# Pacing of the cached-row gathers behind the previous fresh-row gathers on the GpSimd queue of the attention phase

A Trainium2 kernel in raw Bass, reviewed for correctness before it was run.

## The reference

~~~python
import numpy as np
import jax
import jax.numpy as jnp
def _softmax(x, axis=-1):
    return jax.nn.softmax(x, axis=axis)
def _gelu(x):
    return jax.nn.gelu(x, approximate=True)
def _silu(x):
    return jax.nn.silu(x)
def _sigmoid(x):
    return jax.nn.sigmoid(x)
def _layernorm(x, axis=-1, eps=1e-05):
    m = jnp.mean(x, axis=axis, keepdims=True)
    v = jnp.var(x, axis=axis, keepdims=True)
    return (x - m) / jnp.sqrt(v + eps)
def _scatter_add(tgt, idx, src, axis=0):
    return tgt.at[idx].add(src)
def _segment_sum(src, seg, n):
    return jax.ops.segment_sum(src, seg, n)
kernel_name = 'mk_cond_resid_d4_seqx_r4_e2dbf8'
def setup_inputs(seed: int=0):
    np.random.seed(seed)
    _w = jnp.asarray
    def _rec_inputs():
        import jax
        import jax.numpy as jnp
        _rk = jax.random.key(seed)
        x = -7.109e-05 + 0.9999 * jax.random.normal(jax.random.fold_in(_rk, 1), (64, 64, 512), jnp.float32)
        _lenS = 64 - jax.random.randint(jax.random.fold_in(_rk, 7), (64,), 0, max(1, 64 // 4) + 1, jnp.int32)
        _lenS2 = 64 - jax.random.randint(jax.random.fold_in(_rk, 8), (64,), 0, max(1, 64 // 4) + 1, jnp.int32)
        itok_B_1_198 = jax.random.randint(jax.random.fold_in(_rk, 11), (64,), 1, 199, jnp.int32)
        itok_Bx257_0_4111 = jax.random.randint(jax.random.fold_in(_rk, 12), (64, 257), 0, 1028, jnp.int32)
        itok_B_37_3939 = jax.random.randint(jax.random.fold_in(_rk, 13), (64,), 37, 985, jnp.int32)
        itok_B_0_15 = jax.random.randint(jax.random.fold_in(_rk, 14), (64,), 0, 16, jnp.int32)
        itok_B_0_6 = jax.random.randint(jax.random.fold_in(_rk, 15), (64,), 0, 7, jnp.int32)
        return (x, itok_B_1_198, itok_Bx257_0_4111, itok_B_37_3939, itok_B_0_15, itok_B_0_6)
    x, itok_B_1_198, itok_Bx257_0_4111, itok_B_37_3939, itok_B_0_15, itok_B_0_6 = _rec_inputs()
    def _L0_cond_setup():
        import jax, jax.numpy as jnp
        import numpy as np
        B, C, T = (128, 64, 512)
        S, D = (200, 64)
        key = jax.random.key(seed)
        k1, k2, k3 = jax.random.split(key, 3)
        x = jax.random.normal(k1, (B, C, T), dtype=jnp.float32)
        conditions = jax.random.randint(k2, (B,), 0, S, dtype=jnp.int64)
        weights = jax.random.normal(k3, (S, C, D), dtype=jnp.float32) / jnp.sqrt(jnp.float32(C))
        return {'x': x, 'conditions': conditions, 'weights': weights}
    _L0_cond_all = _L0_cond_setup()
    _L0_cond_in = {k: v for k, v in _L0_cond_all.items() if k in ('weights',)}
    del _L0_cond_all
    def _L1_cond_setup():
        import jax, jax.numpy as jnp
        import numpy as np
        H, G, HD = (8, 4, 64)
        GSZ = H // G
        BLOCK = 16
        WINDOW = 256
        SCALE = 256.0 ** (-0.5)
        EPS = 1e-06
        THETA = 10000.0
        B, T, D = (16, 4, 512)
        NBLK = 257
        def _rms(x, scale):
            var = jnp.mean(x * x, axis=-1, keepdims=True)
            return x * jax.lax.rsqrt(var + EPS) * (1.0 + scale)
        def _rope(x, pos):
            half = HD // 2
            inv = 1.0 / THETA ** (jnp.arange(half, dtype=jnp.float32) / half)
            ang = pos[:, :, None].astype(jnp.float32) * inv
            cos = jnp.cos(ang)[:, None, :, :]
            sin = jnp.sin(ang)[:, None, :, :]
            x1, x2 = (x[..., :half], x[..., half:])
            return jnp.concatenate([x1 * cos - x2 * sin, x2 * cos + x1 * sin], axis=-1)
        key = jax.random.key(seed)
        ks = jax.random.split(key, 10)
        inv_d = 1.0 / np.sqrt(D)
        return {'x': jax.random.normal(ks[0], (B, T, D), jnp.float32), 'Wq': jax.random.normal(ks[1], (H * HD, D), jnp.float32) * inv_d, 'Wk': jax.random.normal(ks[2], (G * HD, D), jnp.float32) * inv_d, 'Wv': jax.random.normal(ks[3], (G * HD, D), jnp.float32) * inv_d, 'Wo': jax.random.normal(ks[4], (D, H * HD), jnp.float32) * inv_d, 'q_norm_scale': jax.random.normal(ks[5], (HD,), jnp.float32) * 0.02, 'k_norm_scale': jax.random.normal(ks[6], (HD,), jnp.float32) * 0.02, 'k_blocks': jax.random.normal(ks[7], (B * NBLK, G, BLOCK, HD), jnp.float32), 'v_blocks': jax.random.normal(ks[8], (B * NBLK, G, BLOCK, HD), jnp.float32), 'block_tables': jnp.arange(B * NBLK, dtype=jnp.int32).reshape(B, NBLK), 'kv_lens': jax.random.randint(ks[9], (B,), 0, 1024, dtype=jnp.int32)}
    _L1_cond_all = _L1_cond_setup()
    _L1_cond_in = {k: v for k, v in _L1_cond_all.items() if k in ('Wq', 'Wk', 'Wv', 'Wo', 'q_norm_scale', 'k_norm_scale', 'k_blocks', 'v_blocks')}
    del _L1_cond_all
    def _L2_cond_setup():
        import jax, jax.numpy as jnp
        import numpy as np
        key = jax.random.key(seed)
        k1, k2, k3, k4 = jax.random.split(key, 4)
        B, S, IN, OUT, E = (64, 64, 512, 512, 16)
        bound = 1.0 / np.sqrt(IN)
        x = jax.random.normal(k1, (B, S, IN), dtype=jnp.float32)
        idx = jax.random.randint(k2, (B,), 0, E, dtype=jnp.int64)
        W = jax.random.uniform(k3, (E, IN, OUT), dtype=jnp.float32, minval=-bound, maxval=bound)
        b = jnp.full((E, OUT), 0.1, dtype=jnp.float32)
        return {'x': x, 'id': idx, 'W': W, 'b': b}
    _L2_cond_all = _L2_cond_setup()
    _L2_cond_in = {k: v for k, v in _L2_cond_all.items() if k in ('W', 'b')}
    del _L2_cond_all
    def _L3_cond_setup():
        import jax, jax.numpy as jnp
        import numpy as np
        B, T, D_IN, D_OUT = (16, 512, 512, 512)
        N_ADAPTERS, RANK = (8, 16)
        key = jax.random.key(seed)
        k_x, k_w, k_a, k_b, k_s, k_idx = jax.random.split(key, 6)
        x = jax.random.normal(k_x, (B, T, D_IN), dtype=jnp.float32)
        W = jax.random.normal(k_w, (D_OUT, D_IN), dtype=jnp.float32) * (1.0 / np.sqrt(D_IN))
        A = jax.random.normal(k_a, (N_ADAPTERS, RANK, D_IN), dtype=jnp.float32) * 0.02
        Bm = jax.random.normal(k_b, (N_ADAPTERS, D_OUT, RANK), dtype=jnp.float32) * 0.02
        scalings = jnp.ones((N_ADAPTERS,), dtype=jnp.float32)
        adapter_idx = jax.random.randint(k_idx, (B,), 0, N_ADAPTERS, dtype=jnp.int32)
        return {'x': x, 'W': W, 'A': A, 'Bm': Bm, 'scalings': scalings, 'adapter_idx': adapter_idx}
    _L3_cond_all = _L3_cond_setup()
    _L3_cond_in = {k: v for k, v in _L3_cond_all.items() if k in ('W', 'A', 'Bm', 'scalings')}
    del _L3_cond_all
    return {'x': x, 'itok_B_1_198': itok_B_1_198, 'itok_Bx257_0_4111': itok_Bx257_0_4111, 'itok_B_37_3939': itok_B_37_3939, 'itok_B_0_15': itok_B_0_15, 'itok_B_0_6': itok_B_0_6, 'L0_cond_weights': _L0_cond_in['weights'], 'L1_cond_Wq': _L1_cond_in['Wq'], 'L1_cond_Wk': _L1_cond_in['Wk'], 'L1_cond_Wv': _L1_cond_in['Wv'], 'L1_cond_Wo': _L1_cond_in['Wo'], 'L1_cond_q_norm_scale': _L1_cond_in['q_norm_scale'], 'L1_cond_k_norm_scale': _L1_cond_in['k_norm_scale'], 'L1_cond_k_blocks': _L1_cond_in['k_blocks'], 'L1_cond_v_blocks': _L1_cond_in['v_blocks'], 'L2_cond_W': _L2_cond_in['W'], 'L2_cond_b': _L2_cond_in['b'], 'L3_cond_W': _L3_cond_in['W'], 'L3_cond_A': _L3_cond_in['A'], 'L3_cond_Bm': _L3_cond_in['Bm'], 'L3_cond_scalings': _L3_cond_in['scalings']}
def reference(x, itok_B_1_198, itok_Bx257_0_4111, itok_B_37_3939, itok_B_0_15, itok_B_0_6, L0_cond_weights, L1_cond_Wq, L1_cond_Wk, L1_cond_Wv, L1_cond_Wo, L1_cond_q_norm_scale, L1_cond_k_norm_scale, L1_cond_k_blocks, L1_cond_v_blocks, L2_cond_W, L2_cond_b, L3_cond_W, L3_cond_A, L3_cond_Bm, L3_cond_scalings):
    import jax
    import jax.numpy as jnp
    def _L0_cond_ref(x, conditions, weights):
        import jax, jax.numpy as jnp
        import numpy as np
        B, C, T = (128, 64, 512)
        S, D = (200, 64)
        w = weights[conditions]
        return jnp.einsum('bct,bcd->bdt', x, w)
    def _L1_cond_ref(x, Wq, Wk, Wv, Wo, q_norm_scale, k_norm_scale, k_blocks, v_blocks, block_tables, kv_lens):
        import jax, jax.numpy as jnp
        import numpy as np
        H, G, HD = (8, 4, 64)
        GSZ = H // G
        BLOCK = 16
        WINDOW = 256
        SCALE = 256.0 ** (-0.5)
        EPS = 1e-06
        THETA = 10000.0
        B, T, D = (16, 4, 512)
        NBLK = 257
        def _rms(x, scale):
            var = jnp.mean(x * x, axis=-1, keepdims=True)
            return x * jax.lax.rsqrt(var + EPS) * (1.0 + scale)
        def _rope(x, pos):
            half = HD // 2
            inv = 1.0 / THETA ** (jnp.arange(half, dtype=jnp.float32) / half)
            ang = pos[:, :, None].astype(jnp.float32) * inv
            cos = jnp.cos(ang)[:, None, :, :]
            sin = jnp.sin(ang)[:, None, :, :]
            x1, x2 = (x[..., :half], x[..., half:])
            return jnp.concatenate([x1 * cos - x2 * sin, x2 * cos + x1 * sin], axis=-1)
        Bx, Tx, _ = x.shape
        q = jnp.einsum('btd,od->bto', x, Wq).reshape(Bx, Tx, H, HD).transpose(0, 2, 1, 3)
        k = jnp.einsum('btd,od->bto', x, Wk).reshape(Bx, Tx, G, HD).transpose(0, 2, 1, 3)
        v = jnp.einsum('btd,od->bto', x, Wv).reshape(Bx, Tx, G, HD).transpose(0, 2, 1, 3)
        q = _rms(q, q_norm_scale)
        k = _rms(k, k_norm_scale)
        pos = kv_lens[:, None] + jnp.arange(Tx, dtype=jnp.int32)
        q = _rope(q, pos)
        k = _rope(k, pos)
        slot = pos // BLOCK
        off = pos % BLOCK
        blk = jnp.take_along_axis(block_tables, slot, axis=1)
        k_blocks = k_blocks.at[blk, :, off, :].set(k.transpose(0, 2, 1, 3))
        v_blocks = v_blocks.at[blk, :, off, :].set(v.transpose(0, 2, 1, 3))
        k_all = k_blocks[block_tables].transpose(0, 2, 1, 3, 4).reshape(Bx, G, -1, HD)
        v_all = v_blocks[block_tables].transpose(0, 2, 1, 3, 4).reshape(Bx, G, -1, HD)
        S = k_all.shape[2]
        qg = q.reshape(Bx, G, GSZ, Tx, HD)
        scores = jnp.einsum('bghtd,bgsd->bghts', qg, k_all) * SCALE
        kpos = jnp.arange(S, dtype=jnp.int32)
        allowed = (kpos[None, None, :] <= pos[:, :, None]) & (kpos[None, None, :] > pos[:, :, None] - WINDOW)
        scores = jnp.where(allowed[:, None, None, :, :], scores, -jnp.inf)
        p = jax.nn.softmax(scores, axis=-1)
        o = jnp.einsum('bghts,bgsd->bghtd', p, v_all).reshape(Bx, H, Tx, HD)
        o = o.transpose(0, 2, 1, 3).reshape(Bx, Tx, H * HD)
        return jnp.einsum('bto,do->btd', o, Wo)
    def _L2_cond_ref(x, id, W, b):
        import jax, jax.numpy as jnp
        import numpy as np
        Wg = W[id]
        bg = b[id]
        out = jnp.einsum('bsi,bio->bso', x, Wg) + bg[:, None, :]
        return out
    def _L3_cond_ref(x, W, A, Bm, scalings, adapter_idx):
        import jax, jax.numpy as jnp
        import numpy as np
        B, T, D_IN, D_OUT = (16, 512, 512, 512)
        N_ADAPTERS, RANK = (8, 16)
        H = jnp.einsum('btd,od->bto', x, W)
        A_b = A[adapter_idx]
        B_b = Bm[adapter_idx]
        s_b = scalings[adapter_idx]
        xa = jnp.einsum('btd,brd->btr', x, A_b)
        delta = jnp.einsum('btr,bor->bto', xa, B_b)
        delta = jax.lax.stop_gradient(delta * s_b[:, None, None])
        return H + delta
    x = x + _L0_cond_ref(x, itok_B_1_198, L0_cond_weights)
    x = x + _L1_cond_ref(x, L1_cond_Wq, L1_cond_Wk, L1_cond_Wv, L1_cond_Wo, L1_cond_q_norm_scale, L1_cond_k_norm_scale, L1_cond_k_blocks, L1_cond_v_blocks, itok_Bx257_0_4111, itok_B_37_3939)
    x = x + _L2_cond_ref(x, itok_B_0_15, L2_cond_W, L2_cond_b)
    x = x + _L3_cond_ref(x, L3_cond_W, L3_cond_A, L3_cond_Bm, L3_cond_scalings, itok_B_0_6)
    return x
_drawn_inputs = setup_inputs
def setup_inputs(seed=0):
    import zlib
    import numpy as np
    out = dict(_drawn_inputs(seed))
    spreads = {'L2_cond_b': (0.10000000149011612, 0.6), 'L3_cond_scalings': (1.0, 0.6)}
    factors = {'L1_cond_Wk': 13.451,
     'L1_cond_q_norm_scale': 8.0,
     'L1_cond_k_norm_scale': 64.0,
     'L1_cond_k_blocks': 2.838,
     'L1_cond_Wv': 2.685}
    for name, (base, spread) in spreads.items():
        noise = np.random.default_rng([zlib.crc32(name.encode()), seed]).standard_normal(out[name].shape)
        drawn = base * np.exp(spread * noise) if base else spread * noise
        out[name] = jnp.asarray(drawn.astype(out[name].dtype))
    for name, factor in factors.items():
        out[name] = (out[name] * factor).astype(out[name].dtype)
    return out
~~~

## The kernel before

This version passed the check below.

Parts that the change does not touch are left out, as marked.

~~~python
from contextlib import ExitStack
import concourse.bass as bass
from concourse import mybir
F32 = mybir.dt.float32
I32 = mybir.dt.int32
F32R = mybir.dt.float32r
BF16 = mybir.dt.bfloat16
ALU = mybir.AluOpType
ACT = mybir.ActivationFunctionType
AXX = mybir.AxisListType.X
NB, T, D = 64, 64, 512
PAIRS = NB // 2
P = 128
KC = D // P
H, G, HD = 8, 4, 64
GP = G // 2
BLOCK, NBLK, NPOOL = 16, 257, 4112
WINDOW = 256
SCALE = 256.0 ** -0.5
EPS = 1e-6
SLOTS = 21
SPAN = SLOTS * BLOCK
CH = SPAN // 3
NCH = 3
WSLOTS = 5
NW = NB * WSLOTS
SLOT_MAX = NBLK - SLOTS
RUNS, WRUNS = NBLK - SLOTS + 1, NBLK - WSLOTS + 1
MSPLIT = 512 // (2 * BLOCK)
A_MAX = (NBLK * BLOCK - T) - BLOCK * SLOT_MAX
MASKW = SPAN + A_MAX
BIG = float(1 << 17)
NEG = -1e30
KVW = 2 * G * HD
E, NA, RANK, S0 = 16, 8, 16, 200
BD_CLEARED = 3
IDENT_MADE = 5
N_CONST = 19
SPLACE = NB * SLOTS // 3
SPER = SLOTS // 3
SHIFTW = CH + (SPER - 1) * BLOCK
EARLY = 8
PI = 3.141592653589793
C1, C2 = 6.28125, 0.0019353071795864769
MAGIC = 12582912.0
class Pair:
    def __init__(self, i, par):
        self.i, self.par, self.n = i, par, i * 2 + par
    def move(self, by):
        return Pair(self.i + (self.par + by) // 2, (self.par + by) % 2)
def at(tile, per_tile, i):
    return tile * per_tile + (i + 1)
# ... lines 53 to 65 left out
def build(nc, t, out):
    ctx = ExitStack()
    with ctx:
        def sb(name, shape, dt=F32):
            return ctx.enter_context(nc.sbuf_tensor(name, shape, dt))
        def sem(name):
            return ctx.enter_context(nc.semaphore(name))
        bank = [ctx.enter_context(nc.psum_tensor(f"bank{i}", [P, 512], F32)) for i in range(8)]
        x1_d = nc.dram_tensor("x1_scratch", [PAIRS, P, D], F32).ap()
        qt_d = nc.dram_tensor("qt_scratch", [PAIRS, P, D], F32).ap()
        kv_d = nc.dram_tensor("kv_scratch", [NB * T, KVW], F32).ap()
        tab_d = nc.dram_tensor("tab_scratch", [NB, SLOTS], F32).ap()
        tabw_d = nc.dram_tensor("tabw_scratch", [NB, WSLOTS], F32).ap()
# ... lines 79 to 93 left out
        KVE = sb("KVE", [CH, 2 * NCH * KVW])
        idxs_e = sb("idxs_e", [CH, 2, 2 * NCH], I32)
        QT = sb("QT", [P, 2, KC, T])
        NWO = KC * D
# ... lines 98 to 105 left out
        s_posin = sem("positions_in")
        s_pass_pool = sem("pool_passed")
        s_pass_dve = sem("dve_passed")
        s_prep = sem("prep_step")
# ... lines 110 to 157 left out
        with pa:
            def sa(name, shape, dt=F32):
                return pa.enter_context(nc.sbuf_tensor(name, shape, dt))
# ... lines 161 to 165 left out
            X = sa("X", [P, D])
            X1 = sa("X1", [P, D])
            XTH = sa("XTH", [P, KC, P], F32R)
            XTL = sa("XTL", [P, KC, P], F32R)
            QK = sa("QK", [P, H + G, HD])
            SQ = sa("SQ", [P, H + G, HD])
            RT = sa("RT", [P, H + G, HD])
            SW = sa("SW", [P, H + G, HD])
            KVR = sa("KVR", [P, KVW])
            QR = sa("QR", [P, H, HD])
# ... lines 176 to 237 left out
            N_SMALL = 7
            block = pa.enter_context(nc.Block())
            def bodies(eng, body, between={}):
                cuts = sorted({1, PAIRS - 3, PAIRS - 2, PAIRS - 1, PAIRS} | set(between))
                begin = 0
                for cut in cuts:
                    if cut + 1 - begin <= 2:
                        for p in range(begin, cut + 1):
                            body(p)
                    else:
                        with eng.Fori(begin, cut + 1) as p:
                            body(p)
# ... lines 250 to 259 left out
            RTL, SWL = (X1[:, i * G * HD:(i + 1) * G * HD].rearrange("p (g d) -> p g d", g=G) for i in range(2))
            def is_last(p):
                return isinstance(p, int) and p == PAIRS - 1
            PREP = {}
            @block.vector
            def _(dve):
# ... lines 266 to 418 left out
                R = 5
# ... lines 420 to 545 left out
            def _(sp):
# ... lines 547 to 579 left out
                def body(p):
# ... lines 581 to 589 left out
                    if has_pair(p - 1):
                        if is_last(p - 1):
                            sp.wait_ge(s_krl, 1)
                        else:
                            sp.wait_ge(s_kr, at(p - 1, 1, 0))
                        sp.wait_ge(s_ve, at(p - 1, 1, 0))
                        rows = X if is_last(p - 1) else KVR
                        sp.dma_start(kvd_v[bass.ds(p - 1, 1)], rows[:, :]).then_inc(s_kvo, 16)
                    if is_last(p - 1):
# ... lines 599 to 629 left out
            @block.gpsimd
            def _(pool):
                made = [0]
                def make(ins):
                    made[0] += 1
                    ins.then_inc(s_const, 1)
                    pool.wait_ge(s_const, made[0])
                def counting(tile, step, base, up):
                    make(nc.gpsimd.iota(tile, pattern=[[step, tile.shape[1]]], base=base, channel_multiplier=up))
# ... lines 639 to 664 left out
                def body(p):
# ... lines 666 to 668 left out
                    g = nc.gpsimd
                    pool.wait_ge(s_rope, at(p, 5, 3))
                    g.tensor_tensor(RT[:, :, 0:hh], RT[:, :, 0:hh], SW[:, :, hh:HD], ALU.add).then_inc(s_rsum, 1)
                    pool.wait_ge(s_rsum, at(p, 1, 0))
                    g.tensor_tensor(RT[:, :, hh:HD], RT[:, :, hh:HD], SW[:, :, 0:hh], ALU.add).then_inc(s_sum, 1)
                    pool.wait_ge(s_sum, at(p, 1, 0))
                    pool.wait_ge(s_ri, at(p, 1, 0))
                    wait(pool, s_kvo, 16 * p)
                    g.tensor_tensor(KVR[:, 0:G * HD].rearrange("p (g d) -> p g d", g=G), RT[:, H:H + G, :],
                                    ri[:, H:H + G].unsqueeze(2).to_broadcast([P, G, HD]),
                                    ALU.mult).then_inc(s_kr, 1)
                    wait(pool, s_qtp, p)
                    g.tensor_tensor(QR[:, :, :], RT[:, 0:H, :], ri[:, 0:H].unsqueeze(2).to_broadcast([P, H, HD]),
                                    ALU.mult).then_inc(s_qr, 1)
                def pages():
                    pool.wait_ge(s_prep, PREP["rows"])
                    for out_, table, rows, runs in ((tabi21, "tab21", row21, RUNS), (tabi5, "tab5", row5, WRUNS)):
                        pool.indirect_dma_start(
                            out=out_[:, :], out_offset=None, in_=t[table],
                            in_offset=bass.IndirectOffsetOnAxis(ap=rows[:, 0:1], axis=0),
                            bounds_check=NB * runs - 1, oob_is_err=False).then_inc(s_tabg, 16)
                def first_rows(b, c):
                    def run():
                        if c == 0:
                            pool.wait_ge(s_idx, 1)
                            nc.gpsimd.tensor_copy(idxs_e[:, b, :], idxT[:, :, b:b + 1].rearrange("p a o -> p (a o)")
                                                  ).then_inc(s_reg_e[b], 1)
                            pool.wait_ge(s_reg_e[b], 1)
                        a = (b * NCH + c) * KVW
                        pool.indirect_dma_start(
                            out=KVE[:, a:a + KVW], out_offset=None, in_=t["pool"],
                            in_offset=bass.IndirectOffsetOnAxis(ap=idxs_e[:, b, c:c + 1], axis=0),
                            bounds_check=NPOOL * BLOCK - 1, oob_is_err=False).then_inc(s_old_e[b], 16)
                    return run
                early = {25: first_rows(0, 0), 26: in_turn(first_rows(0, 1), first_rows(0, 2))}
                early.update({27 + c: first_rows(1, c) for c in range(NCH)})
                bodies(pool, body, {9: pages} | early)
                pool.wait_ge(s_kvo, 16 * PAIRS)
                pool.wait_ge(s_old_e[0], 16 * NCH)
                for c in range(NCH):
                    pool.indirect_dma_start(
                        out=KVE[:, c * KVW:(c + 1) * KVW], out_offset=None, in_=kv_d,
                        in_offset=bass.IndirectOffsetOnAxis(ap=idxs_e[:, 0, NCH + c:NCH + c + 1], axis=0),
# ... lines 712 to 786 left out
            def _(pe):
# ... lines 788 to 790 left out
                    for i2 in range(WSLOTS):
                        for i in range(WSLOTS):
                            last = mm(bank[5][0:NB, i2 * BLOCK:(i2 + 1) * BLOCK],
                                      later[:, i, :].rearrange("p (b s) -> p b s", s=WSLOTS)[:, :, i2],
                                      v80b[:, i * BLOCK:(i + 1) * BLOCK], start=(i == 0), stop=(i == WSLOTS - 1))
                    last.then_inc(s_cnt, 1)
                def writers():
                    pe.wait_ge(s_prep, PREP["uc"])
                    for n in range(3):
                        for i in range(WSLOTS):
                            last = mm(bank[5 + n][0:NB, 0:SPLACE], uc[:, i, :, :].rearrange("p h u -> p (h u)"),
                                      mr[i][:, n * SPLACE:(n + 1) * SPLACE],
                                      start=(i == 0), stop=(i == WSLOTS - 1))
                        last.then_inc(s_lw, 1)
                def placed():
                    pe.wait_ge(s_prep, PREP["parts"])
                    by = parts[:, :].rearrange("p (b c j) -> p j c b", c=NCH, j=SPER)
                    out_ = bank[5][0:CH, 0:NCH * NB].rearrange("p (c b) -> p c b", c=NCH)
                    for j in range(SPER):
                        at_ = (SPER - 1 - j) * BLOCK
                        mm(out_, shift[:, at_:at_ + CH], by[:, j], start=(j == 0), stop=(j == SPER - 1))
                    flat_ = phys[:, :, :].rearrange("p a b -> p (a b)")
                    for c in range(NCH):
                        last = nc.tensor.transpose(bank[6][0:CH, c * NB:(c + 1) * NB], flat_[:, c * CH:(c + 1) * CH],
                                                   ident[0:NB, 0:NB])
                    last.then_inc(s_placed, 1)
                middle = {0: lambda: l0(1), 19: counts, 21: writers, 23: placed}
                def l0(q):
                    pe.wait_ge(s_xin, at(q, 16, 15))
                    pe.wait_ge(s_bd, at(q, 32, 31))
                    wait(pe, s_x1, q)
                    mm(bank[0][:, :], bd[:, :], X[:, :], start=True, stop=True).then_inc(s_l0, 1)
                def xt(q):
                    pe.wait_ge(s_x1, at(q, 1, 0))
                    wait(pe, s_xt, q)
                    for k in range(KC):
                        last = nc.tensor.transpose(bank[1][:, k * P:(k + 1) * P], X1[:, k * P:(k + 1) * P],
                                                   ident[:, :])
                    last.then_inc(s_xtp, 1)
                def keys_and_values(p):
                    if not is_last(p):
                        wait(pe, s_ve, p)
                    exact_products(mm, bank[6 if is_last(p) else 3][:, :], [(XTH[:, k, :], XTL[:, k, :], wqh[:, k, 512:1024],
                                                        wql[:, k, 512:1024]) for k in range(KC)],
                                   True, True).then_inc(s_kvps, 1)
                def body(p):
                    if has_pair(p):
                        pe.wait_ge(s_xt, at(p, 1, 0))
                        if is_last(p):
                            keys_and_values(p)
                        wait(pe, s_qe, p)
                        for k in range(KC):
                            if isinstance(p, int) and p == 0:
                                pe.wait_ge(s_wq, k + 1)
                            last = exact_products(mm, bank[2][:, :], [(XTH[:, k, :], XTL[:, k, :], wqh[:, k, 0:512],
                                                                       wql[:, k, 0:512])], k == 0, k == KC - 1)
                        last.then_inc(s_qps, 1)
                        if isinstance(p, int) and p in middle:
                            middle[p]()
                        if not is_last(p):
                            keys_and_values(p)
                    if has_pair(p + 1):
                        xt(p + 1)
                    if has_pair(p + 2):
                        l0(p + 2)
                    if has_pair(p - 1):
                        pe.wait_ge(s_qr, at(p - 1, 1, 0))
                        wait(pe, s_qt, p - 1)
                        for c in range(KC):
                            last = nc.tensor.transpose(bank[4][:, c * P:(c + 1) * P],
                                                       QR[:, 2 * c:2 * c + 2, :].rearrange("p a b -> p (a b)"),
                                                       ident[:, :])
                        last.then_inc(s_qtp, 1)
                def busy(n):
                    for _ in range(n):
                        mm(bank[6][:, 0:P], ident[:, :], ident[:, :], start=True, stop=True)
                pe.wait_ge(s_const, IDENT_MADE)
                busy(20)
                l0(0)
                busy(4)
                xt(0)
                busy(8)
                bodies(pe, body, {p: lambda: None for p in (18, 19, 20, 21, 22, 23)})
        pb = ExitStack()
        with pb:
            def sbt(name, shape, dt=F32):
                return pb.enter_context(nc.sbuf_tensor(name, shape, dt))
            KV = [KVE[:, i * NCH * KVW:(i + 1) * NCH * KVW].rearrange("p (c f) -> p c f", c=NCH) for i in range(2)]
            KV += [sbt(f"KV{i}", [CH, NCH, KVW]) for i in range(2, 4)]
            idxs = [idxs_e[:, i, :] for i in range(2)] + [sbt(f"idxs{i}", [CH, 2 * NCH], I32) for i in range(2, 4)]
            FM = [sbt(f"FM{i}", [P, SPAN]) for i in range(4)]
            QB = [sbt(f"QB{i}", [P, 2, KC, T]) for i in range(2)]
            KT = [sbt(f"KT{i}", [P, GP, SPAN]) for i in range(2)]
            SM = [sbt(f"SM{i}", [P, SPAN]) for i in range(2)]
            PR = [sbt(f"PR{i}", [P, SPAN]) for i in range(2)]
            PT = [sbt(f"PT{i}", [CH, NCH, P]) for i in range(2)]
            OTH = sbt("OTH", [P, KC, 2, T], F32R)
            OTL = sbt("OTL", [P, KC, 2, T], F32R)
            mx = sbt("mx", [P, 8])
            nb = sbt("nb", [P, 8])
            rs = sbt("rs", [P, 8])
            rinv = sbt("rinv", [P, 8])
            W2 = [[sbt(f"W2{i}{b}", [P, KC * D]) for b in range(2)] for i in range(2)]
            XB1 = sbt("XB1", [P, D])
            XB2 = sbt("XB2", [P, D])
            XB3 = sbt("XB3", [P, D])
            W3E = sbt("W3E", [P, NA * KC * D])
            BB = sbt("BB", [P, D])
            XO = QT[:, :, :, :].rearrange("p b c t -> p (b c t)")
            XT2 = sbt("XT2", [P, KC, 2, T])
            XT3 = sbt("XT3", [P, KC, 2, T])
            s_reg = s_reg_e + [sem(f"gather_args{i}") for i in range(2, 4)]
            s_fm = [sem(f"window_mask_in{i}") for i in range(4)]
            s_old = s_old_e + [sem(f"kv_old{i}") for i in range(2, 4)]
            s_new = s_new_e + [sem(f"kv_new{i}") for i in range(2, 4)]
            s_qin = [sem(f"qt_in{i}") for i in range(2)]
            s_x1in = sem("x1_in")
            s_w2in = [[sem(f"w2_in{i}{b}") for b in range(2)] for i in range(2)]
            s_ost = sem("out_stored")
            s_ktp = sem("keys_turned")
            s_kt = sem("kt_ready")
            s_s = sem("scores_done")
            s_mx = sem("max_ready")
            s_m = sem("masked_ready")
            s_e = sem("probs_ready")
            s_ptp = sem("probs_turned")
            s_pt = sem("pt_ready")
            s_pv = sem("pv_done")
            s_rinv = sem("sums_inverted")
            s_pn = sem("probs_normalised")
            s_oth = sem("ot_high")
            s_ot = sem("ot_ready")
            s_o = sem("o_done")
            s_x2 = sem("x2_ready")
            s_x2p = sem("x2_turned")
            s_xt2 = sem("x2t_ready")
            s_bb = sem("bias_rows_in")
            s_xbb = sem("bias_added")
            s_l2 = sem("l2_done")
            s_x3 = sem("x3_ready")
            s_x3p = sem("x3_turned")
            s_xt3 = sem("x3t_ready")
            s_low = sem("adapter_product_done")
            s_w3 = sem("adapted_weight_ready")
            s_w3c = sem("adapted_weight_copied")
            s_l3 = sem("l3_done")
            s_xo = sem("out_ready")
            block = pb.enter_context(nc.Block())
            def bodies(eng, body):
                for n in range(4):
                    body(Pair(n // 2, n % 2), True, n >= 1, n >= 2)
                with eng.Fori(2, PAIRS // 2 - 1) as i:
                    body(Pair(i, 0), True, True, True)
                    body(Pair(i, 1), True, True, True)
                for n in range(PAIRS - 2, PAIRS + 2):
                    body(Pair(n // 2, n % 2), n < PAIRS, n <= PAIRS, True)
            FOLDS = [(a, k) for a in range(NA) for k in range(KC)]
            N_FOLDS = NA * KC
            def last_pair(pr):
                return isinstance(pr.n, int) and pr.n == PAIRS - 1
            @block.gpsimd
            def _(pool):
                def places(pr, b):
                    k, n = 2 * pr.par + b, pr.n * 2 + b
                    wait_all(pool, s_pass_pool, (s_new[k], 16 * NCH * pr.i))
                    nc.gpsimd.tensor_copy(idxs[k][:, :], idxT[:, :, bass.ds(n, 1)].rearrange("p a o -> p (a o)")
                                          ).then_inc(s_reg[k], 1)
                def body(pr, attention, dense, adapted):
                    if not attention:
                        return
                    p = pr.n
                    def used(b):
                        return 8 * (p - 2) + 4 * (b + 1)
                    def held(b):
                        k = 2 * pr.par + b
                        wait_all(pool, s_pass_pool, (s_pv, used(b)), (s_reg[k], at(pr.i, 1, 0)))
                        for c in range(NCH):
                            pool.indirect_dma_start(
                                out=KV[k][:, c, :], out_offset=None, in_=t["pool"],
                                in_offset=bass.IndirectOffsetOnAxis(ap=idxs[k][:, c:c + 1], axis=0),
                                bounds_check=NPOOL * BLOCK - 1, oob_is_err=False).then_inc(s_old[k], 16)
                    def fresh(b):
                        k = 2 * pr.par + b
                        wait_all(pool, s_pass_pool, (s_old[k], at(pr.i, 16 * NCH, 16 * NCH - 1)))
                        for c in range(NCH):
                            pool.indirect_dma_start(
                                out=KV[k][:, c, :], out_offset=None, in_=kv_d,
                                in_offset=bass.IndirectOffsetOnAxis(ap=idxs[k][:, NCH + c:NCH + c + 1], axis=0),
                                bounds_check=NB * T - 1, oob_is_err=False).then_inc(s_new[k], 16)
                    first = isinstance(p, int) and p == 0
                    if not first:
                        held(0)
                        places(pr, 1)
                        fresh(0)
                        held(1)
                    else:
                        fresh(1)
                    if not last_pair(pr):
                        places(pr.move(1), 0)
                    if not first:
                        fresh(1)
                bodies(pool, body)
            @block.sync
            def _(sp):
                def queries(pr):
                    wait(sp, s_s, 8 * (pr.n - 1))
                    sp.dma_start(QB[pr.par][:, :, :, :].rearrange("p b c t -> p (b c t)"),
                                 qt_d[bass.ds(pr.n, 1)]).then_inc(s_qin[pr.par], 16)
                def store(q):
                    sp.wait_ge(s_xo, at(q, 1, 0))
                    sp.dma_start(out_v[bass.ds(q, 1)], XO).then_inc(s_ost, 16)
                def windows(pr):
                    for b in range(2):
                        k, n = 2 * pr.par + b, pr.n * 2 + b
                        m0 = sp.value_load(moff[0:1, bass.ds(n, 1)], min_val=0, max_val=A_MAX)
                        wait(sp, s_mx, 8 * (pr.n - 2) + 4 * (b + 1))
                        sp.dma_start(FM[k][:, :], mask[:, bass.ds(m0, SPAN)]).then_inc(s_fm[k], 16)
                queries(Pair(0, 0))
                windows(Pair(0, 0))
                def body(pr, attention, dense, adapted):
                    p = pr.n
                    def landed(b):
                        ahead = pr.move(1 + b)
                        if not (isinstance(p, int) and ahead.n >= PAIRS):
                            wait(sp, s_old[2 * ahead.par + 1 - b], at(ahead.i, 16 * NCH, 16 * NCH - 1))
                    def weights(b):
                        e = sp.value_load(eid[0:1, bass.ds(p * 2 + b, 1)], min_val=0, max_val=E - 1)
                        wait(sp, s_l2, p - 1)
                        landed(b)
                        sp.dma_start(W2[pr.par][b][:, :], w2_v[bass.ds(e, 1)]).then_inc(s_w2in[pr.par][b], 16)
                    def bias_rows():
                        numbers = [sp.value_load(eid[0:1, bass.ds(p * 2 + b, 1)], min_val=0, max_val=E - 1)
                                   for b in range(2)]
                        wait(sp, s_xbb, p)
                        for b, e in enumerate(numbers):
                            sp.dma_start(BB[b * T:(b + 1) * T, :], b2_v[bass.ds(e, 1)]).then_inc(s_bb, 16)
                    if isinstance(p, int) and p == 0:
                        sp.wait_ge(s_new[1], 16 * NCH)
                    if attention:
                        weights(0)
                    if adapted:
                        store(p - 2)
                    if not attention:
                        return
                    wait(sp, s_x2, p)
                    sp.dma_start(XB1[:, :], x1_d[bass.ds(p, 1)]).then_inc(s_x1in, 16)
                    if isinstance(p, int) and p == 0:
                        sp.wait_ge(s_qto, 16 * PAIRS)
                    if not last_pair(pr):
                        queries(pr.move(1))
                        windows(pr.move(1))
                    bias_rows()
                    weights(1)
                bodies(sp, body)
                sp.wait_ge(s_ost, 16 * PAIRS)
            @block.scalar
            def _(act):
                def copy(dst, src):
                    return nc.scalar.activation(dst, src, ACT.Copy)
                def keys(pr, b, gp):
                    act.wait_ge(s_ktp, at(pr.n, 4, 2 * b + gp))
                    copy(KT[b][:, gp, :], bank[4][:, 0:SPAN]).then_inc(s_kt, 1)
                def exp(p, u):
                    act.wait_ge(s_m, at(p, 8, u))
                    wait(act, s_ptp, p * 8 + u - 1)
                    nc.scalar.activation(PR[u % 2][:, :], SM[u % 2][:, :], ACT.Exp, bias=nb[:, u:u + 1],
                                         scale=SCALE, accum_out=rs[:, u:u + 1]).then_inc(s_e, 1)
                def probs(p, u):
                    act.wait_ge(s_ptp, at(p, 8, u))
                    wait(act, s_pv, p * 8 + u - 1)
                    copy(PT[u % 2][:, :, :].rearrange("p c t -> p (c t)"),
                         bank[2 + u % 2][0:CH, 0:NCH * P]).then_inc(s_pt, 1)
                def heads(p, b):
                    act.wait_ge(s_pv, at(p, 8, 4 * b + 3))
                    wait(act, s_o, p)
                    copy(OTH[:, :, b, :], bank[5][:, 0:256].rearrange("p (c t) -> p c t", c=KC)).then_inc(s_oth, 1)
                def body(pr, attention, dense, adapted):
                    p, q, r = pr.n, pr.n - 1, pr.n - 2
                    if adapted:
                        act.wait_ge(s_x3p, at(r, 1, 0))
                        copy(XT3[:, :, :, :].rearrange("p k b t -> p (k b t)"), bank[7][:, :]).then_inc(s_xt3, 1)
                    if dense:
                        probs(q, 6)
                        probs(q, 7)
                    if attention:
                        exp(p, 0)
                        exp(p, 1)
                    if dense:
                        heads(q, 1)
                    if attention:
                        keys(pr, 1, 0)
                        probs(p, 0)
                        probs(p, 1)
                        exp(p, 2)
                        exp(p, 3)
                        probs(p, 2)
                        probs(p, 3)
                        exp(p, 4)
                        exp(p, 5)
                        keys(pr, 1, 1)
                        heads(p, 0)
                    if dense:
                        act.wait_ge(s_x2p, at(q, 1, 0))
                        copy(XT2[:, :, :, :].rearrange("p k b t -> p (k b t)"), bank[7][:, :]).then_inc(s_xt2, 1)
                    if attention:
                        probs(p, 4)
                        probs(p, 5)
                        exp(p, 6)
                        exp(p, 7)
                        if not last_pair(pr):
                            keys(pr.move(1), 0, 0)
                            keys(pr.move(1), 0, 1)
                keys(Pair(0, 0), 0, 0)
                keys(Pair(0, 0), 0, 1)
                bodies(act, body)
            @block.vector
            def _(dve):
                v = nc.vector
                def low(dst, exact, high):
                    return v.tensor_tensor(dst, exact, high.bitcast(F32), ALU.subtract)
                def masked(pr, u):
                    p, k = pr.n, 2 * pr.par + u // 4
                    wait_all(dve, s_pass_dve, (s_fm[k], at(pr.i, 16, 15)), (s_e, p * 8 + u - 1), (s_s, at(p, 8, u)))
                    v.tensor_tensor_reduce(out=SM[u % 2][:, :], in0=bank[u % 2][:, 0:SPAN], in1=FM[k][:, :],
                                           scale=1.0, scalar=-3e38, op0=ALU.add, op1=ALU.max,
                                           accum_out=mx[:, u:u + 1]).then_inc(s_mx, 1)
                    dve.wait_ge(s_mx, at(p, 8, u))
                    v.tensor_scalar(nb[:, u:u + 1], mx[:, u:u + 1], -SCALE, None, ALU.mult).then_inc(s_m, 1)
                def norm(p, j):
                    dve.wait_ge(s_e, at(p, 8, 2 * j + 1))
                    v.reciprocal(rinv[:, 2 * j:2 * j + 2], rs[:, 2 * j:2 * j + 2]).then_inc(s_rinv, 1)
                    dve.wait_ge(s_rinv, at(p, 4, j))
                    for g2 in range(2):
                        v.tensor_scalar(PR[g2][:, :], PR[g2][:, :], rinv[:, 2 * j + g2:2 * j + g2 + 1], None,
                                        ALU.mult).then_inc(s_pn, 1)
                def heads(p, b):
                    dve.wait_ge(s_oth, at(p, 2, b))
                    low(OTL[:, :, b, :], bank[5][:, 0:256].rearrange("p (c t) -> p c t", c=KC),
                        OTH[:, :, b, :]).then_inc(s_ot, 1)
                def x3(q):
                    dve.wait_ge(s_l2, at(q, 1, 0))
                    v.tensor_tensor(XB3[:, :], bank[6][:, :], XB3[:, :], ALU.add).then_inc(s_x3, 1)
                def adapted_weights(a, b):
                    for i in range(a, b):
                        ad, k = FOLDS[i]
                        dve.wait_ge(s_low, i + 1)
                        v.scalar_tensor_tensor(W3E[:, i * D:(i + 1) * D], bank[6 + i % 2][:, :], scb[:, ad:ad + 1],
                                               w3[:, k, :], ALU.mult, ALU.add).then_inc(s_w3, 1)
                def folded(pr, place):
                    if isinstance(pr.n, int) and pr.n == 0:
                        adapted_weights(3 * place, 3 * place + 3)
# ... lines 1142 to 1207 left out
            def _(pe):
# ... lines 1209 to 1215 left out
                def keys(pr, b, gp):
                    k = 2 * pr.par + b
                    if gp == 0:
                        pe.wait_ge(s_new[k], at(pr.i, 16 * NCH, 16 * NCH - 1))
                    for c in range(NCH):
                        last = nc.tensor.transpose(bank[4][:, c * CH:(c + 1) * CH],
                                                   KV[k][:, c, gp * P:(gp + 1) * P], ident[0:CH, 0:CH])
                    last.then_inc(s_ktp, 1)
                def scores(pr, j):
                    p, b, gp = pr.n, j // 2, j % 2
                    if j == 0:
                        pe.wait_ge(s_qin[pr.par], at(pr.i, 16, 15))
                    pe.wait_ge(s_kt, at(p, 4, j))
                    wait(pe, s_mx, p * 8 + 2 * j)
                    for g2 in range(2):
                        rows = slice(g2 * HD, (g2 + 1) * HD)
                        mm(bank[g2][:, 0:SPAN],
                           QB[pr.par][rows, b, 2 * gp:2 * gp + 2, :].rearrange("p c t -> p (c t)"),
                           KT[b][rows, gp, :], start=True, stop=True).then_inc(s_s, 1)
                def turn(p, u):
# ... lines 1236 to 1241 left out
                def values(pr, j):
# ... lines 1243 to 1246 left out
                    for c in range(NCH):
                        for g2 in range(2):
                            g = 2 * gp + g2
                            last = mm(bank[5][g2 * HD:(g2 + 1) * HD, gp * P:(gp + 1) * P],
                                      KV[2 * pr.par + b][:, c, (G + g) * HD:(G + g + 1) * HD], PT[g2][:, c, :],
                                      start=(c == 0), stop=(c == NCH - 1))
                            if c == NCH - 1:
                                last.then_inc(s_pv, 1)
                def output(q, a, b):
                    if a == 0:
# ... lines 1257 to 1262 left out
                def expert(pr, a, b):
# ... lines 1264 to 1266 left out
                    for k in range(a, b):
                        for half in range(2):
                            if k == 0:
                                pe.wait_ge(s_w2in[pr.par][half], at(pr.i, 16, 15))
                            last = mm(bank[6][half * T:(half + 1) * T, :], XT2[:, k, half, :],
                                      W2[pr.par][half][:, k * D:(k + 1) * D], start=(k == 0), stop=(k == KC - 1),
                                      skip_group_check=True)
                    if b == KC:
                        last.then_inc(s_l2, 1)
                def dense3(r, ad, a, b):
                    for k in range(a, b):
                        pe.wait_ge(s_w3c, at(r, KC, k))
                        for half in range(2):
                            weight = w3[:, k, :] if half else W3E[:, bass.ds(ad * (KC * D) + k * D, D)]
                            last = mm(bank[6][half * T:(half + 1) * T, :], XT3[:, k, half, :], weight,
                                      start=(k == 0), stop=(k == KC - 1), skip_group_check=True)
# ... lines 1283 to 1293 left out
                def body(pr, attention, dense, adapted):
                    p, q, r = pr.n, pr.n - 1, pr.n - 2
                    before, more = pr.move(-1), attention and not last_pair(pr)
                    if attention:
                        scores(pr, 0)
# ... lines 1299 to 1356 left out
                    if more:
                        pe.wait_ge(s_kt, at(p, 4, 3))
                        keys(pr.move(1), 0, 0)
                    if dense:
                        expert(before, 2, KC)
                    if more:
                        pe.wait_ge(s_kt, at(p + 1, 4, 0))
                        keys(pr.move(1), 0, 1)
                    products(pr, 7)
                keys(Pair(0, 0), 0, 0)
# ... lines 1367 to 1369 left out
def kernel(**inputs):
# ... lines 1371 to 1378 left out
    wo = a["L1_cond_Wo"].reshape(D, H, HD)[:, order].reshape(D, H * HD)
    def rows(pool):
        return pool.transpose(0, 2, 1, 3).reshape(NPOOL * BLOCK, G * HD)
    def rows3(w):
        out = np.zeros((2, 4, RANK, NA // 2, D), w.dtype)
# ... lines 1384 to 1386 left out
    arrays = {
# ... lines 1388 to 1401 left out
        "woT": wo.T,
        "pool": np.concatenate([rows(a["L1_cond_k_blocks"]), rows(a["L1_cond_v_blocks"])], axis=1),
        "w2": a["L2_cond_W"].reshape(E, KC, P, D).transpose(0, 2, 1, 3).reshape(E * P, KC * D),
        "b2": a["L2_cond_b"],
# ... lines 1406 to 1411 left out
    t = {k: nc.dram_tensor(f"in_{k}", v.shape, mybir.dt.from_np(v.dtype), kind="ExternalInput").ap()
         for k, v in arrays.items()}
    out = nc.dram_tensor("out_dram", (NB * T, D), F32, kind="ExternalOutput").ap()
# ... lines 1415 to 1418 left out
~~~

## The change

In the attention phase, `held(b)` gathers old key/value rows from the pool into `KV[k]`, and `fresh(b)` then overlays rows from `kv_d`. The change makes each `held` also wait until most of the `fresh` gathers issued just before it have landed, so that fewer gathers compete on the DMA engines. The semaphore is found from the pair and batch whose `fresh` came last: the previous pair's batch 1 for `held(0)`, and the same pair's batch 0 for `held(1)`. The threshold leaves one of the three chunks outstanding so that the queue does not run dry.

~~~diff
--- before.py
+++ after.py
@@ -962,9 +962,11 @@
                     def used(b):
                         return 8 * (p - 2) + 4 * (b + 1)
                     def held(b):
                         k = 2 * pr.par + b
-                        wait_all(pool, s_pass_pool, (s_pv, used(b)), (s_reg[k], at(pr.i, 1, 0)))
+                        ahead = pr if b else pr.move(-1)
+                        wait_all(pool, s_pass_pool, (s_pv, used(b)), (s_reg[k], at(pr.i, 1, 0)),
+                                 (s_new[2 * ahead.par + 1 - b], at(ahead.i, 16 * NCH, 16 * (NCH - 1) - 1)))
                         for c in range(NCH):
                             pool.indirect_dma_start(
                                 out=KV[k][:, c, :], out_offset=None, in_=t["pool"],
                                 in_offset=bass.IndirectOffsetOnAxis(ap=idxs[k][:, c:c + 1], axis=0),
~~~

## The check

The check is the build for the chip, then a run in the instruction-level simulator with its race detector on. The run must end, and the outputs must be finite and agree with the reference within bounds. The ways it can end:

A. it passes
B. a data race: two accesses to the same memory (SBUF, PSUM or DRAM) that nothing orders, a PSUM bank conflict among them
C. a semaphore race: a wait that different increments can meet, or an increment or clear that is not ordered with a wait and can change what the wait sees
D. deadlock or hang: instructions wait on each other for ever, whether the build finds the cycle, the simulator stops, or the run times out
E. NaN or inf turns up in an output or on the way
F. wrong values: finite, but they differ from the reference by more than the check allows
G. a read of memory that was never written or still holds another tile's data, or an access out of bounds
H. the build refuses the kernel: no space, an operand or instruction that the hardware rules do not allow, or a check of the builder such as low-precision accumulation
I. the chip stops the program with an error

## The review, before the run

The edit only adds a wait on the GpSimd stream. What can break is the index, the count, a cycle of waits, or the meaning of the wait itself.

**Which semaphore.** For `held(0)`, `ahead = pr.move(-1)` and the index is `2 * ahead.par + 1`.
- Pair 1 (i=0, par=1): `move(-1)` gives (0,0), hence `s_new[1]`, raised by `fresh(1)` in the `first` branch of pair 0.
- Pair 2 (i=1, par=0): `(0-1)//2 = -1` and `(-1)%2 = 1`, so (0,1) and `s_new[3]`, raised by `fresh(1)` of pair 1.
- `held(1)` takes `ahead = pr` and `s_new[2*par]`, raised by `fresh(0)` one statement earlier.

In the loop `ahead.i` is `i - 1` or `i`; the PE body already uses `pr.move(-1)`. Indices are right.

**Deadlock.** Each awaited gather has already been issued by the same stream. It depends only on `s_old`, which an earlier `held` raised, or `first_rows` for pair 0. No engine can close a cycle through it. Pair 0 never calls `held`; pairs 32 and 33 return at `if not attention`.

**Buffers.** `KV[k]` is still guarded by `(s_pv, used(b))`. For pair 1, `used(0)` is -4, as before the change. `idxs[k]` is rewritten only after `places` sees the full `16 * NCH * pr.i` on `s_new[k]`. The PE still waits for all 48 in `keys`. No consumer relies on the new wait for data, so it cannot change values or open a data race. Shapes, PSUM banks and numerics are untouched.

**`wait_all` with three entries.** The helper is not shown. `masked` already passes three register-valued waits on the vector engine, so three entries are probably acceptable on GpSimd too.

**The threshold.** `at(ahead.i, 16 * NCH, 16 * (NCH - 1) - 1)` with NCH = 3 is `48*i + 32`. `fresh` issues three gathers back to back, each with `.then_inc(s_new[k], 16)` and no wait between them. So 48 increments are in flight on one semaphore, and the wait asks for 32 of them.

The full count of 48 can only mean that all three landed. The count of 32 has no single meaning: gathers 0 and 1, or 0 and 2, or 1 and 2, or partial counts from all three. The Trainium skill's page "DMA: Bandwidth & Descriptors" says each DMA's 16 increments come from engines that finish independently, that an intermediate value does not tell which bytes landed, and that sharing a queue does not order completion.

`held(1)` directly follows `fresh(0)`, and `held(0)` of the next pair directly follows `fresh(1)` from pair 1 on. The third gather is therefore normally still outstanding when the wait is evaluated. This occurs twice per pair over pairs 1 to 31, which is 62 waits; the first is pair 1's `held(0)` on `s_new[1] >= 32`.

Every other visible wait on a semaphore shared by several DMAs asks for a whole group: `at(pr.i, 16 * NCH, 16 * NCH - 1)` for `s_old` and `s_new`, and `at(q, 32, 31)` for `s_bd`. Transfers that may overlap get separate semaphores: `s_fm[0..3]`, `s_qin[0..1]`, `s_w2in[i][b]`. The new line is the only visible wait that asks for part of a group in flight.

A race detector that wants each wait met by a definite set of increments should report it, even though the wait only paces the queue. It would pass if the detector treats gathers of one GpSimd queue as completing in order, since 32 would then always mean chunks 0 and 1. No line shown closes that doubt. Waiting for all `16 * NCH`, or giving the chunks separate semaphores, would remove it.

Least trust: the `16 * (NCH - 1) - 1` threshold on `s_new` in `held`.

Chances: A 25%, B 2%, C 66%, D 3%, E 0.5%, F 1%, G 0.5%, H 1.5%, I 0.5%.

Forecast: C.

## The result

The version failed with a semaphore race.

~~~text
SemaphoreRace: Pool (I-2694) waits for semaphore $159 kv_new1 >= 32, which can be met by Pool (I-2683) (incremented it to 16), Pool (I-2686) (incremented it to 32) and also by Pool (I-2686) (incremented it to 32), Pool (I-2689) (incremented it to 48): on hardware the wait may pass after either.
~~~

## Why

**The fault.** It is the count in the added wait of `held`: `(s_new[2 * ahead.par + 1 - b], at(ahead.i, 16 * NCH, 16 * (NCH - 1) - 1))`. With `at` returning `tile * per_tile + (i + 1)` and `NCH = 3`, it comes to 48 × `ahead.i` + 32. The semaphore is raised by `fresh`, which issues three gathers with `.then_inc(s_new[k], 16)` and puts no wait between them. So 48 increments can be in flight while the wait asks for 32.

**Counting out the message.** The semaphore is `kv_new1`, the threshold 32.
1. A threshold of 32 needs `ahead.i = 0`. Index 1 needs `b = 0` and `ahead.par = 0`. So `ahead` is pair 0 and the waiter is `held(0)` of pair 1.
2. Pair 0 takes the branch `else: fresh(1)`. It issues three gathers on `s_new[1]`, whose running totals are 16, 32 and 48. These fit I-2683, I-2686 and I-2689 in order.
3. Next in Pool's code is `places(pr.move(1), 0)`. It waits on `s_new[2]` for 0, copies indices and raises `s_reg[2]`. Nothing there waits on `s_new[1]`.
4. Pair 1's `held(0)` then waits on `s_pv` for -4, `s_reg[2]` for 1 and `s_new[1]` for 32.

Nothing orders the three completions before that wait. The first and second gathers together give 32, and so do the second and third. Those are the two alternatives the tool prints. The printed totals follow issue order, but the checker does not take issue order as completion order.

**Same form elsewhere.** `held(1)` comes straight after `fresh(0)`, and from pair 2 on `held(0)` comes straight after the previous pair's `fresh(1)`. Those waits have the same defect by reading. The tool names only the first.

**Repair.** None is shown. The smallest one is to ask for the whole group (not run):

`(s_new[2 * ahead.par + 1 - b], at(ahead.i, 16 * NCH, 16 * NCH - 1))`

This asks for 48 × (`ahead.i` + 1). Only all three gathers of that group, on top of the earlier complete groups, can reach it. The next increments on the same semaphore come from a later `fresh` on the same Pool stream, after this wait. It is the count that PE already uses in `keys` and `fresh` uses for `s_old`. It cannot block for ever, because the three gathers are issued before the wait and depend only on waits the stream has already passed.

It removes the ambiguity rather than hiding it, since the wait then has one meaning. The price is that no fresh gather stays outstanding when the next old gathers begin. If that overlap matters, one semaphore per chunk would let the wait name chunks 0 and 1 exactly (not run). Taking the added wait out restores the version that passed.

**Not involved.** `ahead = pr if b else pr.move(-1)` picks the right group in every trip. The `s_pv` and `s_reg` entries stand as before. The gathers' addresses and bounds are unchanged.

**Not settled.** The body of `wait_all` is left out, so how its entries become instructions is unknown. Whether anything else fails is also unknown, because this report is the only one shown. No run shows whether the pacing helps speed.

## On a chip

Wrong values are unlikely from this wait: by the code it only paces the queue, since `KV[k]` is still guarded by `s_pv`, `idxs[k]` by the full count in `places`, and PE still waits for all three gathers. The ambiguity is nevertheless real on hardware, because the Trainium skill's page "DMA: Bandwidth & Descriptors" says that a DMA's 16 increments come from engines that finish independently and that the same queue does not order completion. The wait could therefore pass with parts of any of the three chunks outstanding.

## The review in hindsight

The review named the fault, the letter and the very wait that fired: "the first is pair 1's `held(0)` on `s_new[1] >= 32`". The deciding step was to compute the threshold as 48i + 32, set it against three increments of 16 with no wait between them, and ask which subsets could reach 32. Its list includes both pairs that the tool prints. It also kept apart two questions that are easily merged: whether the wait protects data (it does not) and whether the wait has a definite meaning (it does not).

One step was left unstated. The adjacency argument covers `held(1)`, and `held(0)` only "from pair 1 on", that is, after the first wait. For the reported wait, `places(pr.move(1), 0)` stands between `fresh(1)` and `held(0)`. Reading it shows a wait on `s_new[2]` only and a raise of `s_reg[2]`, so the conclusion holds.

## What to carry to other kernels

When several DMAs raise one semaphore with no wait between them, wait only for the total of the whole group, and check that no later DMA on that semaphore can change what that wait sees. A partial multiple of 16 does not say which transfers have landed, and issuing them from one queue does not help. Check this even for a wait that only throttles and guards no data, because the race detector rejects it all the same. If a partial wait is wanted, give each transfer that may be in flight its own semaphore.
